# A change to a kernel

A Trainium2 kernel in raw Bass. Each change is traced through the code before it is run; then its result is given, and at the end why.

## The inputs

The reference program's inputs, by name, type and shape:

~~~text
x: float32 [4, 256, 256]
ctx_2048: float32 [4, 64, 256]
itok_BxS_0_1023: int32 [4, 256]
L0_xattn_ln_w: float32 [256]
L0_xattn_ln_b: float32 [256]
L0_xattn_wq: float32 [2048, 256]
L0_xattn_wq_scale: float32 []
L0_xattn_q_in_scale: float32 [256]
L0_xattn_wqx: float32 [2048, 256]
L0_xattn_wqx_scale: float32 []
L0_xattn_qx_in_scale: float32 [256]
L0_xattn_wk: float32 [1024, 256]
L0_xattn_wk_scale: float32 []
L0_xattn_k_in_scale: float32 [256]
L0_xattn_wv: float32 [1024, 256]
L0_xattn_wv_scale: float32 []
L0_xattn_v_in_scale: float32 [256]
L0_xattn_w_kv_x: float32 [2048, 256]
L0_xattn_qln_w: float32 [128]
L0_xattn_qln_b: float32 [128]
L0_xattn_kln_w: float32 [128]
L0_xattn_kln_b: float32 [128]
L0_xattn_qxln_w: float32 [128]
L0_xattn_qxln_b: float32 [128]
L0_xattn_kxln_w: float32 [128]
L0_xattn_kxln_b: float32 [128]
L0_xattn_wproj: float32 [256, 4096]
L0_xattn_proj_w_scale: float32 []
L0_xattn_proj_in_scale: float32 []
L0_xattn_proj_smooth: float32 [4096]
L0_ffn_gate_weight: float32 [32, 256]
L0_ffn_gate_up_proj: float32 [32, 192, 256]
L0_ffn_down_proj: float32 [32, 256, 96]
L0_ffn_similarity: float32 [32, 32]
L1_xattn_W_kvc: float32 [256, 64]
L1_xattn_W_dq: float32 [256, 96]
L1_xattn_W_uq: float32 [96, 2048]
L1_xattn_W_qr: float32 [96, 1024]
L1_xattn_W_uk: float32 [64, 2048]
L1_xattn_W_kr: float32 [64, 64]
L1_xattn_W_uv: float32 [64, 2048]
L1_xattn_W_o: float32 [2048, 256]
L1_ffn_wq_gate: int32 [704, 256]
L1_ffn_s_gate: float32 [704]
L1_ffn_wq_up: int32 [704, 256]
L1_ffn_s_up: float32 [704]
L1_ffn_wq_down: int32 [256, 704]
L1_ffn_s_down: float32 [256]
~~~

## The kernel

This version passes the check below. Parts that the changes do not touch are left out, as marked.

~~~python
from contextlib import ExitStack
import concourse.bass as bass
from concourse import mybir
import numpy as np
ALU = mybir.AluOpType
ACT = mybir.ActivationFunctionType
F32 = mybir.dt.float32
FR = mybir.dt.float32r
BF = mybir.dt.bfloat16
U16 = mybir.dt.uint16
U32 = mybir.dt.uint32
I32 = mybir.dt.int32
# ... lines 13 to 22 left out
NPRE = 7
# ... lines 24 to 26 left out
        self.sem = ctx.enter_context(nc.semaphore(name))
        self.at = {k: by * (i + 1) for i, k in enumerate(keys)}
class Once:
    def __init__(self, e, banks=None):
        self.e, self.banks, self.seen = e, banks, {}
    def wait_ge(self, sem, value):
        if self.seen.get(sem.name, 0) < value:
            self.e.wait_ge(sem, value)
            self.seen[sem.name] = value
    def filled(self, key):
        b, n = self.banks.ended[key]
        self.wait_ge(self.banks.full[b], n)
        return b
    def emptied(self, key):
        b, n = self.banks.at[key]
        self.wait_ge(self.banks.free[b], n)
class Steps:
    def __init__(self, sem):
        self.sem, self.n = sem, 0
    def up(self):
        self.n += 1
        return self.n
# ... lines 49 to 59 left out
def attention_order(do):
# ... lines 61 to 78 left out
    for n in range(len(units) + 5):
# ... lines 80 to 97 left out
            do("ln", 3)
        if s % 4 == 2 and gp < 3 and k == 2:
            do("kx", gp + 1)
        if s % 4 == 0 and 0 < s < STEPS and k == 2:
            do("kt", gp)
        if s % 4 == 0 and 0 < s < STEPS and k == 3:
            do("vx", gp)
        if s > 1 and k == 0:
            do("project", s - 2, 2)
            do("project", s - 2, 3)
        if s and k == 3:
            do("project", s - 1, 0)
            do("project", s - 1, 1)
        if s == STEPS and k == 1:
            do("keys")
        if s == STEPS and k == 4:
            do("project", s - 1, 2)
            do("project", s - 1, 3)
        if s > 13 and k == 4:
# ... lines 117 to 123 stand in the diff
    do("xs", 3)
    do("logits")
    for n, (j, h) in enumerate(EARLY):
        do("early", j, h)
        if n == 3:
            do("absorb")
        if n == 1:
            do("turn_oh")
        if n == 2:
            do("rows")
        if n == 10:
            do("turn_cw")
    for n in range(len(MOE) + 2):
        if n < len(MOE):
            do("weigh", *MOE[n])
        if n == len(MOE):
            do("outmix")
        if n >= 2:
            do("down", *MOE[n - 2])
# ... lines 143 to 145 left out
def late_order(do):
    for a, b in ((0, 1), (2, 3)):
        do("turn", a)
        do("turn", b)
        do("compress", a)
        do("compress", b)
        if a == 0:
            for part in range(2):
                do("queries", 0, part)
    for n in range(11):
        if n < 8:
            do("scores", n)
        if n % 2 and n > 2:
            do("values", (n - 3) // 2)
        for m in QUERIES.get(n, ()):
            do("queries", m // 2, m % 2)
        if n % 2 == 0 and n > 3:
            do("project", (n - 4) // 2)
        if 0 < n < 9:
            do("turn_p", n - 1)
        if n % 2 == 0 and n > 5:
            do("f_turn", (n - 6) // 2)
# ... lines 168 to 174 stand in the diff
        do("f_down", *FFN[n - 2])
class Banks:
    def __init__(self, nc, ctx):
        self.full = [ctx.enter_context(nc.semaphore(f"full{b}")) for b in range(8)]
        self.free = [ctx.enter_context(nc.semaphore(f"free{b}")) for b in range(8)]
        self.n, self.m = [0] * 8, [0] * 8
        self.at, self.ended = {}, {}
    def fill(self, key, b, counted=True):
        self.n[b] += 1
        self.m[b] += counted
        self.at[key], self.ended[key] = (b, self.n[b]), (b, self.m[b])
    def ring(self, keys, banks, counted=True):
        for i, key in enumerate(keys):
            self.fill(key, banks[i % len(banks)], counted)
def fills(order, kinds):
    out = []
    order(lambda kind, *a: out.extend(kinds.get(kind, lambda *a: [])(*a)))
    return out
def program(nc, A, out):
    ctx = ExitStack()
    with ctx:
# ... lines 196 to 199 left out
        def count(name, keys, by=1):
            return Count(nc, ctx, name, keys, by)
        PS = ctx.enter_context(nc.psum_tensor("PS", [128, 8, 512], F32))
        xt = sb("xt", [128, 8, 256], F32)
# ... lines 204 to 208 left out
        xn = sb("xn", [128, 8, 256], F32)
# ... lines 210 to 304 left out
        with c2:
            fsc = sb("f_sc", [128, 12 + 256], F32, c2)
# ... lines 307 to 317 left out
            fsg = [sb(f"f_sg{i}", [128, 512], F32, c2) for i in range(3)]
            fhh = [sb(f"f_hh{i}", [128, 512], FR, c2) for i in range(3)]
            fhl = [sb(f"f_hl{i}", [128, 512], FR, c2) for i in range(3)]
# ... lines 321 to 323 left out
        fdh, fdl = (flat(xq[z])[:, 0:1536].rearrange("p (j n) -> p j n", j=6) for z in (2, 3))
# ... lines 325 to 330 left out
        for key, b in ((("ln", 0), 3), (("ln", 1), 4), (("kx", 0), 5), (("vx", 0), 6), (("ln", 2), 7), (("ln", 3), 7)):
# ... lines 332 to 344 left out
        B.ring(fills(moe_order, {
            "xs": lambda bb: [("xs", bb)], "logits": lambda: ["lg"], "absorb": lambda: [("aw", z) for z in range(4)],
            "turn_oh": lambda: [("oh", 0), ("oh", 1)], "rows": lambda: [("rr", 0), ("rr", 1)],
            "turn_cw": lambda: ["cw"]}), (4, 5, 6, 7))
        for bb in range(4):
            B.fill(("y", bb), 4 + bb, False)
        late = fills(late_order, {
# ... lines 352 to 355 left out
            "f_turn": lambda bb: [("ft", bb)], "f_front": lambda j, h: [("fg", j, h), ("fu", j, h)]})
        rest = [key for key in late if key[0] not in ("fg", "fu", "lo", "ft")]
        for key in late:
            if key[0] in ("lo", "ft"):
                B.fill(key, 6 + (key[0] == "lo" or key == ("ft", 3)))
            elif key[0] in ("fg", "fu"):
                B.fill(key, 2 * (FFN.index(key[1:]) % 2) + (key[0] == "fu"))
            else:
                B.fill(key, rest.index(key) % 6)
        for bb in range(4):
            B.fill(("y2", bb), 4 + bb, False)
        full, free = B.full, B.free
# ... lines 368 to 370 left out
        projected = count("projected", sp4)
        maxed = count("maxed", normal)
        exped_x = count("exped_x", range(STEPS))
        normed = count("normed", units)
        rounded = count("rounded", [(s, z) for s in range(STEPS) for z in range(2)])
        centred = count("centred", range(4))
        prepared = sem("prepared")
        divided = count("divided", [u for u in QORDER if u[1] != 1])
        w_hi = count("w_hi", [(gp, 2 * PARTS[q] + i) for gp in range(4) for q in range(3) for i in range(2)])
        guessed, rooted = sem("guessed"), sem("rooted")
        quantised = count("quantised", QORDER)
        roots = count("roots", range(STEPS))
        roots_x = count("roots_x", range(4))
        scaled_q = count("scaled_q", [(s, h) for s in range(STEPS) for h in NORMED])
        scaled_x = count("scaled_x", range(4))
        w_lo = count("w_lo", [(0, j) for j in WORDER] + [(gp, j) for gp in range(1, 4) for j in WORDER[:3]])
        w_lo_d = count("w_lo_d", [(gp, j) for gp in range(1, 4) for j in WORDER[3:]])
        p_hi = count("p_hi", [(gp, p) for gp in range(4) for p in range(4)])
        p_lo = count("p_lo", [(gp, p) for gp in range(4) for p in range(4)])
        xn_m = count("xn_m", range(4))
        xs_hi = count("xs_hi", range(4))
# ... lines 392 to 394 left out
        gu_hi = count("gu_hi", range(24))
        gu_lo_p = count("gu_lo_p", range(13))
        gu_lo_d = count("gu_lo_d", range(13, 24))
        dn_lo = count("dn_lo", range(24))
        gate_hi, gate_lo, sim_zero, sim_ready = sem("gate_hi"), sem("gate_lo"), sem("sim_zero"), sem("sim_ready")
        exped_r, onehot, combined = sem("exped_r"), sem("onehot"), sem("combined")
        pairs = [(0, 0), (1, 0)] + EARLY
        multiplied_e = count("multiplied_e", pairs)
        h_hi = count("h_hi", MOE)
        h_lo = count("h_lo", MOE)
        downed = count("downed", MOE)
        xn_l = count("xn_l", range(2))
        f_lo = count("f_lo", range(9))
        masked = sem("masked")
        added = count("added", [(bb, p) for bb in range(4) for p in range(8)])
        maxed_l = count("maxed_l", range(8))
        exped_l = count("exped_l", range(8))
        scaled_l = count("scaled_l", range(8))
        xn_f = count("xn_f", range(4))
        ft_hi = count("ft_hi", range(4))
# ... lines 415 to 421 stand in the diff
        wst_keys += [("gu", j) for j in range(6)]
        wst_keys += [("gu", j) for j in range(6, 24)] + [("f", j) for j in range(9)]
        wst_n = {key: n for n, key in enumerate(wst_keys)}
        wst_in = [sem(f"wst_in{i}") for i in range(3)]
        dst_in = [sem(f"dst_in{i}") for i in range(2)]
        x_in = [sem(f"x_in{h}") for h in range(2)]
        w_in = [sem(f"w_in{j}") for j in range(6)]
        p_in = [sem(f"p_in{p}") for p in range(4)]
        id_in, ctx_in, vec_in = sem("id_in"), sem("ctx_in"), sem("vec_in")
        tb_in, q_in, r_in, router_in, sim_in = sem("tb_in"), sem("q_in"), sem("r_in"), sem("router_in"), sem("sim_in")
        wo_in, fsc_in, seg_in, stored = sem("wo_in"), sem("fsc_in"), sem("seg_in"), sem("stored")
        def staged(key):
            if key[:2] == ("w", 0):
                return (P + PT)[key[2]], w_in[key[2]], 16
            n = wst_n[key]
            return wst[n % 3], wst_in[n % 3], 16 * (n // 3 + 1)
        def consumed(key):
            kind = key[0]
            if kind == "kx":
                b, n = B.ended[key]
                return full[b], n
            if kind == "vx":
                b, n = B.ended[key]
# ... lines 445 to 454 left out
        def tensor(e):
# ... lines 456 to 461 left out
            def emptied(key):
                b, n = B.at[key]
                w.wait_ge(free[b], n)
            def kx(gp):
                src, landed, value = staged(("kx", gp))
# ... lines 467 to 469 left out
                for c in range(2):
                    for k in range(2):
                        t = e.matmul(PS[:, b, c * 256:(c + 1) * 256], ctxT[:, k, c * 128:(c + 1) * 128], src[:, k, :],
                                     start=(k == 0), stop=(k == 1))
                t.then_inc(full[b], 1)
            def vx_(gp):
                src, landed, value = staged(("vx", gp))
                w.wait_ge(landed, value)
                b = fill(("vx", gp))
                for c in range(2):
                    for k in range(2):
                        t = e.matmul(PS[:, b, c * 256:(c + 1) * 256], ctxT[:, k, c * 128:(c + 1) * 128], src[:, k, :],
                                     start=(k == 0), stop=(k == 1))
                t.then_inc(full[b], 1)
            def ln(h):
# ... lines 485 to 487 left out
                for k in range(2):
                    for c in range(2):
                        o = k * 256 + c * 128
                        t = e.transpose(PS[:, b, o:o + 128], xn[:, 2 * h + c, k * 128:(k + 1) * 128], idf[:, :])
# ... lines 492 to 511 left out
            def p2(s, j):
# ... lines 513 to 515 left out
                for hh in range(2):
                    for ci in range(2):
                        o, h = hh * 256 + ci * 128, 2 * j + hh
# ... lines 519 to 554 left out
            def values(s, k):
# ... lines 556 to 565 left out
                else:
# ... lines 567 to 569 left out
                    for g in range(2):
                        for h, b in enumerate(banks):
                            rows = slice(64 * h, 64 * h + 64)
                            t = e.matmul(PS[:, b, g * 256:(g + 1) * 256], vx[rows, bb, g * 128:(g + 1) * 128],
                                         PT[(5 * s + k) % 4][rows, g, :], start=True, stop=True)
# ... lines 575 to 612 left out
            def turn_rows(b, bb):
                for k in range(2):
                    for ci in range(2):
                        o = k * 256 + ci * 128
                        t = e.transpose(PS[:, b, o:o + 128], xn[:, 2 * bb + ci, k * 128:(k + 1) * 128], idf[:, :])
# ... lines 618 to 665 left out
            def rows():
                w.wait_ge(sim_ready, 1)
                for z in range(2):
                    b = fill(("rr", z))
                    emptied(("oh", z))
                    for c in range(4 * z, 4 * z + 4):
                        t = e.matmul(PS[:, b, c % 4 * 128:c % 4 * 128 + 128], OT[:, c, :], bd[:], start=True, stop=True)
                    t.then_inc(full[b], 1)
            def turn_cw():
                b = fill("cw")
                w.wait_ge(combined, 1)
                w.wait_ge(router_in, 64)
                pb = PS[0:96, b, :].bitcast(BF)
                for c in range(8):
                    t = e.transpose(pb[:, c * 128:(c + 1) * 128], c3[:, c, :], idb[:, :])
                t.then_inc(full[b], 1)
            def weigh(j, h):
                if j >= NPRE:
                    early(j, h)
                b = fill(("c", j, h))
# ... lines 686 to 697 stand in the diff
                if j == 0:
                    for bb in (2 * h, 2 * h + 1):
                        fill(("y", bb))
                w.wait_ge(h_hi.sem, h_hi.at[j, h])
                w.wait_ge(h_lo.sem, h_lo.at[j, h])
                w.wait_ge(dn_lo.sem, dn_lo.at[j])
                back(h, mhh[n % 3], mhl[n % 3], dn_of(j), j == 0, j == 23).then_inc(downed.sem, 1)
            def outmix():
                w.wait_ge(wo_in, 32)
                for z in range(4):
                    b = fill(("bp", z))
                    for o in range(2):
                        for p in (2 * z, 2 * z + 1):
                            t = e.matmul(PS[64 * o:64 * o + 64, b, p % 2 * 256:p % 2 * 256 + 256], wuv[:, 2 * p + o, :],
                                         wo[:, 2 * p + o, :], start=True, stop=True)
                    t.then_inc(full[b], 1)
            def keymix():
                for z in range(8):
                    b = fill(("km", z))
# ... lines 717 to 720 left out
            experts = {"early": early, "xs": xs, "logits": logits, "absorb": absorb, "turn_oh": turn_oh, "rows": rows,
# ... lines 722 to 742 left out
            def scores2(c):
                bb, cc = c // 2, c % 2 * 128
# ... lines 745 to 748 left out
                for z in range(2):
# ... lines 750 to 753 left out
                    for p in range(4 * z, 4 * z + 4):
                        t = e.matmul(PS[:, b, p % 4 * 128:p % 4 * 128 + 128], QR[bb % 2][:, p, cc:cc + 128],
# ... lines 756 to 782 left out
                t.then_inc(full[b], 1)
            def f_turn(bb):
                b = fill(("ft", bb))
                w.wait_ge(xn_f.sem, xn_f.at[bb])
                turn_rows(b, bb)
            def f_front(j, h):
                w.wait_ge(f_lo.sem, f_lo.at[j])
                for bb in (2 * h, 2 * h + 1):
                    emptied(("ft", bb))
                W = [a[:, j, :].rearrange("p (g k m) -> p g k m", g=2, k=2) for a in (fh, fl)]
                for gu in range(2):
                    b = fill((("fg", "fu")[gu], j, h))
                    front(W, h, gu, b)
            def f_down(j, h):
                n = FFN.index((j, h))
                if j == 0:
                    for bb in (2 * h, 2 * h + 1):
                        fill(("y2", bb))
# ... lines 801 to 807 stand in the diff
        def scalar(e):
            w = Once(e, B)
            ac = Steps(sem("scalar_steps"))
            def copy(dst, src):
                return e.activation(dst, src, ACT.Copy)
            for o, n in ((vec, "vec"), (sca, "sca"), (ln8, "ln8"), (smo, "smo")):
                e.dma_start(o[:], A[n]).then_inc(vec_in, 16)
            e.dma_start(idf[:], A["idf"]).then_inc(id_in, 16)
            e.dma_start(ctxT[:], A["ctxT"].rearrange("(k p) t -> p k t", p=128)).then_inc(ctx_in, 16)
            def load_w(gp, j):
                src, landed, value = staged(("w", gp, j))
                s, o = (0, 0, 1, 1, 2, 3)[j], slice(j * 256, (j + 1) * 256)
                scale = [vec[:, 4 + 2 * s + k:5 + 2 * s + k] for k in range(2)]
                w.wait_ge(landed, value)
                w.wait_ge(vec_in, 64)
                if gp:
                    w.filled(("p1", gp - 1, 7, j // 2))
                if gp or j < 4:
                    for k in range(2):
                        t = e.activation(WH[:, k, o], src[:, k, :], ACT.Copy, scale=scale[k])
                    t.then_inc(w_hi.sem, 1)
                else:
                    for k in range(2):
                        t = e.activation(src[:, k, :], src[:, k, :], ACT.Copy, scale=scale[k])
                    t.then_inc(ac.sem, 1)
                    w.wait_ge(ac.sem, ac.up())
                    copy(WH[:, :, o], src[:]).then_inc(w_hi.sem, 1)
            def centre(h):
                w.wait_ge(rooted, 1)
                for c in (2 * h, 2 * h + 1):
                    t = e.activation(xn[:, c, :], xt[:, c, :], ACT.Identity, scale=rs[:, c:c + 1], bias=nmr[:, c:c + 1])
# ... lines 839 to 852 left out
            def take_kx(gp):
# ... lines 854 to 856 left out
                copy(flat(kraw), PS[:, b, :]).then_inc(free[b], 1)
            def take_vx(gp):
# ... lines 859 to 863 left out
                for z in range(2):
                    for o in (0, 64):
                        t = copy(v[o:o + 64, :, z, :], ps[64 * z:64 * z + 64])
# ... lines 867 to 913 left out
            def take_turn(s, k):
                b = w.filled(("turn", s, k))
                pt_used(5 * s + k - 4)
                copy(flat(PT[(5 * s + k) % 4]), PS[:, b, :]).then_inc(free[b], 1)
# ... lines 918 to 936 left out
            def load_p(gp, p):
# ... lines 938 to 941 left out
                copy(PH[:, two, :].rearrange("p a b -> p (a b)"), pst[p]).then_inc(p_hi.sem, 1)
            def load_gu(j):
                src, landed, value = staged(("gu", j))
# ... lines 945 to 951 left out
                copy(flat(WH)[:, o:o + 512], flat(src)).then_inc(gu_hi.sem, 1)
            def split_x(bb):
                b = w.filled(("xs", bb))
                w.filled(("p1", 3, 7, PARTS[-1]))
                copy(xq[0][:, :, bb * 256:(bb + 1) * 256],
                     PS[:, b, :].rearrange("p (k t) -> p k t", k=2)).then_inc(xs_hi.sem, 1)
            def take_keys():
                w.wait_ge(p_lo.sem, p_lo.at[3, 2])
                b = w.filled("kc")
                copy(KA[0:64, :], PS[0:64, b, 0:256]).then_inc(free[b], 1)
                b = w.filled("bk")
                w.wait_ge(zeroed, 1)
                for o in (0, 64):
                    t = copy(BDK[o:o + 64, :, o:o + 64], PS[o:o + 64, b, 0:256].rearrange("p (a c) -> p a c", a=4))
                t.then_inc(free[b], 1)
                b = w.filled("kr")
                copy(flat(kt), PS[:, b, :]).then_inc(free[b], 1)
                w.wait_ge(turned_k, 1)
                k23 = K2[:].rearrange("p (a t) -> p a t", a=4)
                for o in (0, 64):
                    copy(KZ[o:o + 64, :, o // 64, :], k23[o:o + 64]).then_inc(keys_in, 1)
# ... lines 973 to 1064 left out
            def early(j, h):
                n = pairs.index((j, h))
# ... lines 1067 to 1071 left out
                copy(msg[n % 2][:], PS[:, b, :]).then_inc(free[b], 1)
# ... lines 1073 to 1076 left out
            copy(flat(gh), gst[:]).then_inc(gate_hi, 1)
            w.emptied("lg")
            e.activation(pr[:], pr[:], ACT.Exp).then_inc(exped_r, 1)
            for n, (j, h) in enumerate(EARLY):
# ... lines 1081 to 1083 left out
                if n == 3:
                    for z in range(4):
                        b = w.filled(("aw", z))
                        copy(AT[:, 4 * z:4 * z + 4, :], PS[0:64, b, 0:384].rearrange("p (h c) -> p h c", h=4)).then_inc(free[b], 1)
                if n == 1:
                    for z in range(2):
                        b = w.filled(("oh", z))
                        copy(OT[:, 4 * z:4 * z + 4, :].rearrange("p a b -> p (a b)"), PS[:, b, :]).then_inc(free[b], 1)
                if n == 2:
                    for z in range(2):
                        b = w.filled(("rr", z))
                        copy(RR[:, 4 * z:4 * z + 4, :].rearrange("p a b -> p (a b)"), PS[:, b, :]).then_inc(free[b], 1)
                if n == 10:
                    b = w.filled("cw")
                    copy(cwT[:], PS[0:96, b, :].bitcast(BF)).then_inc(free[b], 1)
            def split_h(n):
                j, h = MOE[n]
                src = msg[n % 3][:] if j >= NPRE else pre[2 * j + h]
# ... lines 1102 to 1104 left out
                copy(mhh[n % 3][:], src).then_inc(h_hi.sem, 1)
# ... lines 1106 to 1124 left out
            for z in range(4):
                b = w.filled(("bp", z))
                copy(Bp[:, 2 * z:2 * z + 2, :].rearrange("p a b -> p (a b)"), PS[:, b, :]).then_inc(free[b], 1)
            w.wait_ge(combined, 1)
            for z in range(8):
                b = w.filled(("km", z))
                copy(KM[0:96, :, 2 * z:2 * z + 2, :].rearrange("p b h t -> p h b t"),
# ... lines 1132 to 1134 left out
            def take_lt(bb):
                b = w.filled(("lt", bb))
                copy(x2T[:, :, bb * 256:(bb + 1) * 256], PS[:, b, :].rearrange("p (k t) -> p k t", k=2)).then_inc(free[b], 1)
            def take_qc(bb):
                b = w.filled(("qc", bb))
                copy(qcT[:, bb * 256:(bb + 1) * 256], PS[0:96, b, 0:256]).then_inc(free[b], 1)
# ... lines 1141 to 1146 left out
            def take_lp(c):
# ... lines 1148 to 1150 left out
                for z in range(2):
                    b = w.filled(("lp", c, z))
                    copy(PT1[:, 4 * z:4 * z + 4, c % 2 * 128:c % 2 * 128 + 128],
                         PS[:, b, :].rearrange("p (a t) -> p a t", a=4)).then_inc(free[b], 1)
            def take_lv(bb):
                w.filled(("qc", 3))
                if bb:
                    w.filled(("lo", bb - 1))
                for z in range(4):
                    b = w.filled(("lv", bb, z))
                    copy(CT[:, 2 * z:2 * z + 2, :].rearrange("p a b -> p (a b)"), PS[:, b, :]).then_inc(free[b], 1)
            def split_f(bb):
                b = w.filled(("ft", bb))
                copy(xq[0][:, :, bb * 256:(bb + 1) * 256],
                     PS[:, b, :].rearrange("p (k t) -> p k t", k=2)).then_inc(ft_hi.sem, 1)
            for a in (0, 2):
                take_lt(a)
                take_lt(a + 1)
                take_qc(a)
                take_qc(a + 1)
            def gate_f(n):
                j, h = FFN[n]
                b = w.filled(("fg", j, h))
                w.wait_ge(fsc_in, 16)
# ... lines 1175 to 1180 stand in the diff
                if n < 8:
# ... lines 1182 to 1200 stand in the diff
            split_g(len(FFN) - 1)
        def vector(e):
            w = Once(e, B)
            dv = Steps(sem("vector_start"))
            def rsqrt_begin(v, y, signal):
                e.tensor_scalar(v, v, EPS, None, ALU.add).then_inc(dv.sem, 1)
                t = dv.up()
                yield
                w.wait_ge(dv.sem, t)
                e.tensor_scalar(y.bitcast(I32), v.bitcast(I32), 1, None, ALU.logical_shift_right).then_inc(dv.sem, 1)
                t = dv.up()
                yield
                w.wait_ge(dv.sem, t)
                e.tensor_scalar(y.bitcast(I32), y.bitcast(I32), -1.0, float(0x5F3759DF), ALU.mult, ALU.add).then_inc(signal, 1)
                yield
            def ln_steps(bb, n, signal):
                cs, b2 = range(2 * bb, 2 * bb + 2 * n), slice(2 * bb, 2 * bb + 2 * n)
                for c in cs:
                    e.bn_stats(st[:, c, :], xt[:, c, :]).then_inc(dv.sem, 1)
# ... lines 1220 to 1232 left out
                for c in cs:
                    i = e.tensor_scalar(xn[:, c, :], xt[:, c, :], mv[:, c, 0:1], rs[:, c:c + 1], ALU.subtract, ALU.mult)
# ... lines 1235 to 1237 left out
            def quant(y, tmpF, tmpT, dst, signal):
# ... lines 1239 to 1251 left out
                e.tensor_tensor(tmpT, y, tmpF, ALU.add).then_inc(dv.sem, 1)
# ... lines 1253 to 1257 left out
            def ln_first():
                w.wait_ge(x_in[0], 16)
                for c in range(2):
                    e.bn_stats(st[:, c, :], xt[:, c, :]).then_inc(dv.sem, 1)
# ... lines 1262 to 1269 left out
                for c in range(2):
                    t = e.tensor_scalar(xn[:, c, :], xt[:, c, :], mv[:, c, 0:1], rs[:, c:c + 1], ALU.subtract, ALU.mult)
                t.then_inc(centred.sem, 1)
            def ln_rest():
                cs = range(2, 8)
                w.wait_ge(x_in[1], 16)
                for c in cs:
                    e.bn_stats(st[:, c, :], xt[:, c, :]).then_inc(dv.sem, 1)
# ... lines 1278 to 1291 left out
            def ln_guess(b2, signal):
                v, y = mv[:, b2, 1], rs[:, b2]
                e.tensor_scalar(v, v, 1.0 + EPS, EPS * EPS, ALU.mult, ALU.add).then_inc(dv.sem, 1)
# ... lines 1295 to 1301 left out
                e.tensor_scalar(y.bitcast(I32), y.bitcast(I32), -1.0, float(0x5F3759DF), ALU.mult, ALU.add).then_inc(signal, 1)
                yield
            def newton(v, y, m, t):
                for _ in range(3):
# ... lines 1306 to 1314 left out
                    e.scalar_tensor_tensor(y, m, 1.5, y, ALU.add, ALU.mult).then_inc(dv.sem, 1)
# ... lines 1316 to 1340 left out
            def begin_q(s):
# ... lines 1342 to 1350 left out
                e.tensor_tensor(v, six[:, :, 2], six[:, :, 5], ALU.add).then_inc(dv.sem, 1)
# ... lines 1352 to 1358 left out
                e.tensor_scalar(v, v, 1.0 / 128, EPS, ALU.mult, ALU.add).then_inc(dv.sem, 1)
                t_v = dv.up()
                yield
                e.tensor_tensor(m, six[:, :, 1], six[:, :, 4], ALU.add).then_inc(dv.sem, 1)
# ... lines 1363 to 1365 left out
                e.scalar_tensor_tensor(v, dmq[:], 0.25, v, ALU.mult, ALU.add).then_inc(dv.sem, 1)
# ... lines 1367 to 1373 left out
                e.tensor_scalar(y.bitcast(I32), y.bitcast(I32), -1.0, float(0x5F3759DF), ALU.mult, ALU.add).then_inc(roots.sem, 1)
# ... lines 1375 to 1390 left out
            def maxima(s, k):
# ... lines 1392 to 1398 left out
                else:
# ... lines 1400 to 1405 left out
                    e.tensor_tensor(p3, ps3, m[:, 0, :].unsqueeze(2).to_broadcast([128, 8, 64]),
                                    ALU.subtract).then_inc(free[b], 1)
            def norm(s, k):
                P_, m = P[k], sm[k]
                if k < 4:
# ... lines 1411 to 1413 left out
                    e.tensor_tensor(P_[:], P_[:], m[:, 2, 0:2].unsqueeze(2).to_broadcast([128, 2, 256]),
                                    ALU.mult).then_inc(normed.sem, 1)
                else:
                    p3 = flat(P_).rearrange("p (j t) -> p j t", t=64)
                    w.wait_ge(exped_x.sem, exped_x.at[s])
                    e.tensor_reduce(m[:, 1, :], p3, X, ALU.add).then_inc(dv.sem, 1)
# ... lines 1420 to 1422 left out
                    e.tensor_tensor(p3, p3, m[:, 2, :].unsqueeze(2).to_broadcast([128, 8, 64]),
# ... lines 1424 to 1436 left out
            def load_w(gp, j):
                src = staged(("w", gp, j))[0]
# ... lines 1439 to 1441 left out
                for k in range(2):
                    t = e.scalar_tensor_tensor(WL[:, k, o], src[:, k, :], vec[:, 4 + 2 * z + k:5 + 2 * z + k],
                                               WH[:, k, o].bitcast(F32), ALU.mult, ALU.subtract)
                t.then_inc(w_lo_d.sem, 1)
            def add_o(s):
                bb = s % 4
                xv = xt[:, 2 * bb:2 * bb + 2, :].rearrange("p a b -> p (a b)")
# ... lines 1449 to 1452 left out
                e.scalar_tensor_tensor(xv, PS[:, b, :], sproj[:, 0:1], xv, ALU.mult, ALU.add).then_inc(free[b], 1)
# ... lines 1454 to 1466 left out
            e.tensor_tensor(sw[:], ivec[:], vec[:, 0:2].unsqueeze(1).to_broadcast([128, 4, 2]), ALU.mult)
            e.tensor_tensor(sb_[:], ivec[:], vec[:, 2:4].unsqueeze(1).to_broadcast([128, 4, 2]), ALU.mult).then_inc(prepared, 1)
# ... lines 1469 to 1545 left out
            e.tensor_tensor(bd[:], bd[:], tmp[0][:, 0:128], ALU.add).then_inc(dv.sem, 1)
            w.wait_ge(dv.sem, dv.up())
            e.tensor_tensor(bd[:], bd[:], idf[:, :], ALU.add).then_inc(sim_ready, 1)
            iota, i48 = cst[:, 0:32], cst[:, 32:36]
            up = lambda ap, n: ap.unsqueeze(2).to_broadcast([128, ap.shape[1], n])
# ... lines 1551 to 1556 left out
            e.tensor_reduce(s8[:], pr[:], X, ALU.add).then_inc(dv.sem, 1)
# ... lines 1558 to 1573 left out
            e.tensor_tensor(OH[:], up(i8f[:], 32), iota.unsqueeze(1).to_broadcast([128, 64, 32]), ALU.is_equal).then_inc(onehot, 1)
            e.tensor_reduce(s8[:], v8[:], X, ALU.add).then_inc(dv.sem, 1)
# ... lines 1576 to 1584 left out
            for c in range(8):
# ... lines 1586 to 1588 left out
                e.tensor_tensor(tmp[c % 2][:].rearrange("p (j i e) -> p j i e", j=4, i=4),
                                RR[:, c, :].rearrange("p (j e) -> p j e", j=4).unsqueeze(2).to_broadcast([128, 4, 4, 32]),
                                OH[:, c * 8:c * 8 + 4, :].unsqueeze(1).to_broadcast([128, 4, 4, 32]), ALU.mult).then_inc(dv.sem, 1)
                w.wait_ge(dv.sem, dv.up())
                e.tensor_reduce(cand[:, c * 4:c * 4 + 4, :].rearrange("p a b -> p (a b)"),
                                tmp[c % 2][:].rearrange("p (q e) -> p q e", e=32), X, ALU.add).then_inc(dv.sem, 1)
# ... lines 1595 to 1598 left out
            i4b = i48.unsqueeze(1).to_broadcast([128, 32, 4])
# ... lines 1600 to 1617 left out
            e.tensor_reduce(ac_[:], e4[:].rearrange("p (c j) i -> p c i j", j=4), X, ALU.add).then_inc(dv.sem, 1)
            w.wait_ge(dv.sem, dv.up())
            e.tensor_tensor(co[:, :, 0:4], v8[:, :, 0:4], ac_[:], ALU.add).then_inc(dv.sem, 1)
# ... lines 1621 to 1623 left out
            e.tensor_reduce(cw[:], OH[:].rearrange("p (c r) e -> p c e r", r=8), X, ALU.add).then_inc(dv.sem, 1)
# ... lines 1625 to 1632 left out
            def times(j, h, n):
                if j >= NPRE:
                    src = msg[n % 3][:]
                    w.emptied(("g", j, h))
                    b = w.filled(("u", j, h))
                    e.tensor_tensor(src, src, PS[:, b, :], ALU.mult).then_inc(free[b], 1)
                    w.emptied(("u", j, h))
                else:
                    src = pre[2 * j + h]
                    w.wait_ge(multiplied_e.sem, multiplied_e.at[j, h])
                b = w.filled(("c", j, h))
                e.tensor_tensor(src, src, PS[:, b, :], ALU.mult).then_inc(free[b], 1)
            def split_h(n):
                j, h = MOE[n]
                src = msg[n % 3][:] if j >= NPRE else pre[2 * j + h]
                w.emptied(("c", j, h))
                w.wait_ge(h_hi.sem, h_hi.at[j, h])
                e.tensor_tensor(mhl[n % 3][:], src, mhh[n % 3][:].bitcast(F32), ALU.subtract).then_inc(h_lo.sem, 1)
            def load_gu(j):
                src, landed, value = staged(("gu", j))
                o = slice(j % 6 * 512, j % 6 * 512 + 512)
                w.wait_ge(gu_hi.sem, gu_hi.at[j])
                e.tensor_tensor(flat(WL)[:, o], flat(src), flat(WH)[:, o].bitcast(F32), ALU.subtract).then_inc(gu_lo_d.sem, 1)
            def settle(h):
                for bb in (2 * h, 2 * h + 1):
                    xv = xt[:, 2 * bb:2 * bb + 2, :].rearrange("p a b -> p (a b)")
                    w.wait_ge(downed.sem, downed.at[23, h])
                    e.tensor_tensor(xv, PS[:, 4 + bb, :], xv, ALU.add).then_inc(free[4 + bb], 1)
# ... lines 1661 to 1665 left out
            for n in range(len(MOE) + 1):
# ... lines 1667 to 1673 left out
                if n >= MOE.index((23, 0)) + 2 and n < len(MOE):
# ... lines 1675 to 1684 left out
            e.tensor_tensor(dd, segf[:].unsqueeze(2).to_broadcast([128, 8, 64]),
                            tb_[:, 640:704].unsqueeze(1).to_broadcast([128, 8, 64]), ALU.subtract).then_inc(dv.sem, 1)
# ... lines 1687 to 1691 left out
            e.tensor_scalar(mk[:], mk[:], NEG, -NEG, ALU.mult, ALU.add).then_inc(masked, 1)
# ... lines 1693 to 1699 left out
            def soft(c):
# ... lines 1701 to 1705 left out
                for z in range(2):
                    b = w.filled(("ls", c, z))
                    e.scalar_tensor_tensor(S[i][:, z * 512:(z + 1) * 512].rearrange("p (h t) -> p h t", h=8),
                                           PS[:, b, :].rearrange("p (h t) -> p h t", h=8),
                                           float(1.0 / np.sqrt(np.float32(192.0))),
                                           mk[:, c, :].unsqueeze(1).to_broadcast([128, 8, 64]), ALU.mult, ALU.add).then_inc(free[b], 1)
# ... lines 1712 to 1714 left out
            def scale(c):
# ... lines 1716 to 1718 left out
                e.tensor_reduce(s16[i][:, 1, :], s3, X, ALU.add).then_inc(dv.sem, 1)
# ... lines 1720 to 1722 left out
                e.tensor_tensor(s3, s3, s16[i][:, 1, :].unsqueeze(2).to_broadcast([128, 16, 64]),
                                ALU.mult).then_inc(scaled_l.sem, 1)
            def add_l(bb):
                xv = xt[:, 2 * bb:2 * bb + 2, :].rearrange("p a b -> p (a b)")
                b = w.filled(("lo", bb))
                e.tensor_tensor(xv, PS[:, b, :], xv, ALU.add).then_inc(free[b], 1)
                w.emptied(("lo", bb))
                w.emptied(("qc", bb))
                weave(ln_steps(bb, 1, xn_f.sem))
            def split_f(bb):
                b = B.at["ft", bb][0]
                cols = slice(bb * 256, (bb + 1) * 256)
                w.wait_ge(ft_hi.sem, ft_hi.at[bb])
                e.tensor_tensor(xq[1][:, :, cols], PS[:, b, :].rearrange("p (k t) -> p k t", k=2),
                                xq[0][:, :, cols].bitcast(F32), ALU.subtract).then_inc(free[b], 1)
            for part in range(2):
                turn_q(0, part)
            def gate_f(n):
                j, h = FFN[n]
                w.emptied(("fg", j, h))
                w.wait_ge(fsc_in, 16)
                b = w.filled(("fu", j, h))
                e.scalar_tensor_tensor(fsg[n % 3][:], PS[:, b, :], fsc[:, 6 + j:7 + j], fsg[n % 3][:],
                                       ALU.mult, ALU.mult).then_inc(free[b], 1)
            def split_g(n):
                j, h = FFN[n]
                w.emptied(("fu", j, h))
# ... lines 1750 to 1787 stand in the diff
            def load_w(gp, j):
                src = staged(("w", gp, j))[0]
                s, o = (0, 0, 1, 1, 2, 3)[j], slice(j * 256, (j + 1) * 256)
                w.wait_ge(w_hi.sem, w_hi.at[gp, j])
                if gp or j < 4:
                    for k in range(2):
                        t = e.tensor_scalar(src[:, k, :], src[:, k, :], vec[:, 4 + 2 * s + k:5 + 2 * s + k], 1.0, ALU.mult, ALU.mult)
                    t.then_inc(po.sem, 1)
                    w.wait_ge(po.sem, po.up())
                e.tensor_tensor(WL[:, :, o], src[:], WH[:, :, o].bitcast(F32), ALU.subtract).then_inc(w_lo.sem, 1)
            def newton(v, y, n):
                for _ in range(3):
                    e.tensor_tensor(n, y, y, ALU.mult).then_inc(po.sem, 1)
                    w.wait_ge(po.sem, po.up())
                    e.tensor_tensor(n, n, v, ALU.mult).then_inc(po.sem, 1)
                    w.wait_ge(po.sem, po.up())
                    e.tensor_scalar(n, n, -0.5, 1.5, ALU.mult, ALU.add).then_inc(po.sem, 1)
                    w.wait_ge(po.sem, po.up())
                    e.tensor_tensor(y, y, n, ALU.mult).then_inc(po.sem, 1)
                    w.wait_ge(po.sem, po.up())
            def norm_x(gp):
                w.wait_ge(roots_x.sem, roots_x.at[gp])
                newton(mvk[:, :, 1], rsk[:, :], ntq[:, 0:4])
                e.tensor_scalar(mvk[:, :, 0], mvk[:, :, 0], -1.0, 1.0, ALU.mult, ALU.mult).then_inc(po.sem, 1)
                w.wait_ge(po.sem, po.up())
                for i in range(4):
                    v = kraw[:, i // 2, (i % 2) * 128:(i % 2 + 1) * 128]
                    t = e.tensor_scalar(v, v, mvk[:, i, 0:1], rsk[:, i:i + 1], ALU.add, ALU.mult)
                t.then_inc(scaled_x.sem, 1)
            def norm_q(s):
# ... lines 1818 to 1820 left out
                e.tensor_scalar(mvq[:, par, :, 0], mvq[:, par, :, 0], -0.5, 1.0, ALU.mult, ALU.mult).then_inc(po.sem, 1)
                w.wait_ge(po.sem, po.up())
                for h in NORMED:
                    for ci in range(2):
                        v = raw[:, (2 * s + ci) % 4, h * 128:(h + 1) * 128]
                        n = ci * 10 + h
                        t = e.tensor_scalar(v, v, mvq[:, par, n, 0:1], rsq[:, par, n:n + 1], ALU.add, ALU.mult)
                    t.then_inc(scaled_q.sem, 1)
            def load_gu(j):
                src, landed, value = staged(("gu", j))
                o = slice(j % 6 * 512, j % 6 * 512 + 512)
                w.wait_ge(gu_hi.sem, gu_hi.at[j])
                e.tensor_tensor(flat(WL)[:, o], flat(src), flat(WH)[:, o].bitcast(F32), ALU.subtract).then_inc(gu_lo_p.sem, 1)
            def load_dn(j):
                hi, lo = dn_of(j)
                src = dst_[j % 2][:]
# ... lines 1837 to 1841 left out
                e.tensor_scalar(hi, src, 1.0, 1.0, ALU.mult, ALU.mult).then_inc(po.sem, 1)
                w.wait_ge(po.sem, po.up())
                e.tensor_tensor(lo, src, hi.bitcast(F32), ALU.subtract).then_inc(dn_lo.sem, 1)
# ... lines 1845 to 1852 left out
            for s in range(STEPS + 1):
# ... lines 1854 to 1858 left out
                for k in range(5):
                    if s == STEPS and k == 1:
                        w.wait_ge(tb_in, 64)
                        w.emptied("kr")
                        for z in range(2):
                            v = kt[:, z, :].rearrange("p (a t) -> p a t", a=4)
                            t = e.tensor_tensor(v, v, tb_[:, 512 + 64 * z:576 + 64 * z].unsqueeze(1).to_broadcast([128, 4, 64]),
                                                ALU.mult)
                        t.then_inc(po.sem, 1)
                        w.wait_ge(po.sem, po.up())
                        e.tensor_tensor(K2[:], kt[:, 0, :], kt[:, 1, :], ALU.add).then_inc(turned_k, 1)
# ... lines 1870 to 1882 left out
            w.emptied(("o", STEPS - 1))
            for n, (j, h) in enumerate(pairs):
                w.emptied(("g", j, h))
                w.emptied(("u", j, h))
                v = pre[2 * j + h]
                e.tensor_tensor(v, v, msg[n % 2][:], ALU.mult).then_inc(multiplied_e.sem, 1)
                if n > 1 and h == 1:
                    load_gu(j + 6)
            for j in range(16):
                load_dn(j + 8)
            def load_f(j):
                src, landed, value = staged(("f", j))
                if j < 6:
                    hi, lo = fh[:, j, :], fl[:, j, :]
                else:
                    q2 = slice(2 * (j - 6), 2 * (j - 6) + 2)
                    hi, lo = (z[:, q2, :].rearrange("p a b -> p (a b)") for z in (fdh, fdl))
                wf = flat(src)
# ... lines 1901 to 1906 stand in the diff
            def add_q(bb, part):
                if bb > 1:
                    w.filled(("ls", 2 * bb - 3, 1))
                for p in range(4 * part, 4 * part + 4):
                    n = 8 * bb + p
                    w.emptied(("qr", bb, p))
                    e.tensor_tensor(QR[bb % 2][:, p, :], tq[n % 3][:, 0:256], tq[n % 3][:, 256:512],
                                    ALU.add).then_inc(added.sem, 1)
            w.wait_ge(downed.sem, downed.at[MOE[-1]])
            w.filled(("bp", 3))
            for part in range(2):
                add_q(0, part)
            for n in range(5):
                for m in QUERIES[n]:
                    add_q(m // 2, m % 2)
                for j in FPIECES[n]:
                    load_f(j)
        def sync(e):
            w = Once(e, B)
            xin = A["x"].rearrange("(c p) d -> p c d", p=128)
            e.dma_start(xt[:, 0:2, :], xin[:, 0:2, :]).then_inc(x_in[0], 16)
# ... lines 1928 to 1956 left out
            e.dma_start(xt[:, 2:8, :], xin[:, 2:8, :]).then_inc(x_in[1], 16)
# ... lines 1958 to 1992 left out
            for o, n in ((gst, "gate"), (cst, "cst"), (idb, "idb"), (sel, "sel")):
                e.dma_start(o[:], A[n]).then_inc(router_in, 16)
            w.wait_ge(sim_zero, 1)
            for j in range(4):
                e.dma_start(bd[32 * j:32 * j + 32, 32 * j:32 * j + 32], A["sim"]).then_inc(sim_in, 16)
            for o, n in ((wuq[:], "wuq"), (wuk[:], "wuk")):
                e.dma_start(o, A[n]).then_inc(q_in, 16)
            for j in range(6, 13):
                stage(("gu", j))
            for n, (j, h) in enumerate(MOE):
                if h == 1 and NPRE <= j < 18:
                    stage(("gu", j + 6))
                if n > 1 and MOE[n - 2][1] == 1 and MOE[n - 2][0] < 16:
                    stage_dn(MOE[n - 2][0] + 8)
            w.filled(("bp", 3))
            w.emptied(("y", 3))
            e.dma_start(fsc[:], A["fsc"]).then_inc(fsc_in, 16)
            e.dma_start(seg[:], A["seg"]).then_inc(seg_in, 16)
# ... lines 2011 to 2020 stand in the diff
            sync(e)
        @block.scalar
        def _(e):
            scalar(e)
        @block.vector
        def _(e):
            vector(e)
        @block.tensor
        def _(e):
            tensor(e)
        @block.gpsimd
        def _(e):
            gpsimd(e)
def layout(v):
    f = np.ascontiguousarray
    g = {k: np.asarray(a) for k, a in v.items()}
    o = {}
    o["x"] = f(g["x"].reshape(1024, 256))
# ... lines 2039 to 2085 left out
    F = "L1_ffn_"
# ... lines 2087 to 2095 left out
    o["fsc"] = f(np.concatenate([sc.reshape(12, 128).T, np.tile(g[F + "s_down"][None], (128, 1))], axis=1))
# ... lines 2097 to 2108 left out
~~~

## The check

Each version is built for the chip and then run in the instruction-level simulator with its race detector on. The run must end, and the outputs must be finite and agree with the reference within bounds. A version can fail by a data race, a semaphore race, a deadlock, NaN or inf, wrong values, a read of memory that it has not written, or a refusal by the build. The simulator fills memory that was never written with NaN and refuses most reads of bytes that still belong to an earlier tile.

## Change 1, to the kernel above

~~~diff
--- before.py
+++ after.py
@@ -117,7 +117,7 @@
             do("xs", s - 14)
 MOE = [(j, h) for j in range(21) for h in range(2)] + [(j, h) for h in range(2) for j in range(21, 24)]
 EARLY = [(0, 1), (1, 1)] + [(j, h) for j in range(2, NPRE) for h in range(2)]
-FFN = [(j, h) for h in range(2) for j in range(4)] + [(j, h) for j in range(4, 6) for h in range(2)]
+FFN = [(j, h) for h in range(2) for j in range(6)]
 def moe_order(do):
     do("early", 0, 0)
     do("early", 1, 0)
@@ -168,7 +168,7 @@
         if n > 8:
             do("f_front", *FFN[n - 9])
     for n in range(2, len(FFN) + 2):
-        if n == 3:
+        if n == 5:
             do("f_turn", 3)
         if n < len(FFN):
             do("f_front", *FFN[n])
@@ -415,7 +415,8 @@
         f_hi = count("f_hi", FFN)
         f_low = count("f_low", FFN)
         downed_f = count("downed_f", FFN)
-        done = count("done", range(4))
+        done = count("done", [0, 1] + [("rows", ch) for ch in range(4, 8)])
+        ended = count("ended", range(4, 8))
         wst_keys = [("kx", 0), ("vx", 0)]
         for gp in range(1, 4):
             wst_keys += [("w", gp, j) for j in WORDER] + [("kx", gp), ("vx", gp)]
@@ -686,12 +687,14 @@
                 emptied("cw")
                 e.matmul(PS[:, b, :], sel[:, j * 128:(j + 1) * 128], cwT[:, h * 512:(h + 1) * 512],
                          start=True, stop=True).then_inc(full[b], 1)
-            def back(h, hh, hl, D, first, last):
+            def back(h, hh, hl, D, first, last, each=None):
                 for cc in range(4):
                     ch = 4 * h + cc
                     for p, (a, wi) in enumerate(((hh, 0), (hh, 1), (hl, 0))):
                         t = e.matmul(PS[:, 4 + ch // 2, ch % 2 * 256:ch % 2 * 256 + 256], a[:, cc * 128:(cc + 1) * 128], D[wi],
                                      start=(first and p == 0 and ch % 2 == 0), stop=(last and p == 2), skip_group_check=True)
+                    if each:
+                        t.then_inc(each.sem, 1)
                 return t
             def down(j, h):
                 n = MOE.index((j, h))
@@ -801,7 +804,10 @@
                 w.wait_ge(f_hi.sem, f_hi.at[j, h])
                 w.wait_ge(f_low.sem, f_low.at[j, h])
                 w.wait_ge(f_lo.sem, f_lo.at[6 + j // 2])
-                back(h, fhh[n % 3], fhl[n % 3], (fdh[:, j, :], fdl[:, j, :]), j == 0, j == 5).then_inc(downed_f.sem, 1)
+                if (j, h) == FFN[-1]:
+                    back(h, fhh[n % 3], fhl[n % 3], (fdh[:, j, :], fdl[:, j, :]), False, True, ended)
+                else:
+                    back(h, fhh[n % 3], fhl[n % 3], (fdh[:, j, :], fdl[:, j, :]), j == 0, j == 5).then_inc(downed_f.sem, 1)
             late = {"turn": turn2, "compress": compress, "queries": queries, "scores": scores2, "turn_p": turn_p,
                     "values": values2, "project": project2, "f_turn": f_turn, "f_front": f_front, "f_down": f_down}
             late_order(lambda kind, *a: late[kind](*a))
@@ -1175,6 +1181,12 @@
                 if n > 2:
                     w.wait_ge(downed_f.sem, downed_f.at[FFN[n - 3]])
                 e.activation(fsg[n % 3][:], PS[:, b, :], ACT.Silu, scale=fsc[:, j:j + 1]).then_inc(free[b], 1)
+            def split_g(n):
+                j, h = FFN[n]
+                w.emptied(("fu", j, h))
+                if n > 2:
+                    w.wait_ge(downed_f.sem, downed_f.at[FFN[n - 3]])
+                copy(fhh[n % 3][:], fsg[n % 3][:]).then_inc(f_hi.sem, 1)
             for n in range(11):
                 if n % 2 and n > 2:
                     take_lv((n - 3) // 2)
@@ -1182,19 +1194,14 @@
                     exps2(n)
                 if 0 < n < 9:
                     take_lp(n - 1)
+                if n == 10:
+                    split_g(0)
                 if n % 2 == 0 and n > 5:
                     split_f((n - 6) // 2)
                 if n > 8:
                     gate_f(n - 9)
-            def split_g(n):
-                j, h = FFN[n]
-                w.emptied(("fu", j, h))
-                if n > 2:
-                    w.wait_ge(downed_f.sem, downed_f.at[FFN[n - 3]])
-                copy(fhh[n % 3][:], fsg[n % 3][:]).then_inc(f_hi.sem, 1)
-            split_g(0)
             for n in range(2, len(FFN)):
-                if n == 3:
+                if n == 5:
                     split_f(3)
                 gate_f(n)
                 split_g(n - 1)
@@ -1750,38 +1757,42 @@
                 w.wait_ge(f_hi.sem, f_hi.at[j, h])
                 e.tensor_tensor(fhl[n % 3][:], fsg[n % 3][:], fhh[n % 3][:].bitcast(F32), ALU.subtract).then_inc(f_low.sem, 1)
             def finish(bb):
-                xv, nv = xt[:, 2 * bb:2 * bb + 2, :], xn[:, 2 * bb:2 * bb + 2, :]
-                w.wait_ge(downed_f.sem, downed_f.at[5, bb // 2])
-                e.tensor_tensor(nv, PS[:, 4 + bb, :].rearrange("p (a b) -> p a b", a=2),
-                                fsc[:, 12:268].unsqueeze(1).to_broadcast([128, 2, 256]), ALU.mult).then_inc(free[4 + bb], 1)
-                w.emptied(("y2", bb))
-                e.tensor_tensor(xv, xv, nv, ALU.add).then_inc(done.sem, 1)
+                xv = xt[:, 2 * bb:2 * bb + 2, :].rearrange("p a b -> p (a b)")
+                w.wait_ge(downed_f.sem, downed_f.at[5, 0])
+                e.tensor_tensor(xv, PS[:, 4 + bb, :], xv, ALU.add).then_inc(done.sem, 1)
+            def finish_rows(ch):
+                w.wait_ge(ended.sem, ended.at[ch])
+                e.tensor_tensor(xt[:, ch, :], PS[:, 4 + ch // 2, ch % 2 * 256:ch % 2 * 256 + 256], xt[:, ch, :],
+                                ALU.add).then_inc(done.sem, 1)
             for n in range(11):
                 if n < 8:
                     soft(n)
                 for m in QUERIES.get(n, ()):
                     turn_q(m // 2, m % 2)
+                if n in (5, 7):
+                    add_l((n - 5) // 2)
                 if n < 8:
                     scale(n)
-                if n % 2 and n > 4:
-                    add_l((n - 5) // 2)
+                if n == 9:
+                    add_l(2)
+                if n == 10:
+                    split_g(0)
                 if n % 2 == 0 and n > 5:
                     split_f((n - 6) // 2)
+                if n == 10:
+                    add_l(3)
                 if n > 8:
                     gate_f(n - 9)
-            split_g(0)
-            add_l(3)
             for n in range(2, len(FFN) + 1):
-                if n == 3:
+                if n == 5:
                     split_f(3)
                 if n < len(FFN):
                     gate_f(n)
                 split_g(n - 1)
-                if n == FFN.index((5, 0)) + 2:
-                    finish(0)
-                    finish(1)
-            finish(2)
-            finish(3)
+                if n in (8, 9):
+                    finish(n - 8)
+            for ch in range(4, 8):
+                finish_rows(ch)
         def gpsimd(e):
             w = Once(e, B)
             po = Steps(sem("gpsimd_steps"))
@@ -1901,6 +1912,10 @@
                 w.wait_ge(landed, value)
                 e.tensor_scalar(wf, wf.bitcast(I32), -128.0, 1.0, ALU.add, ALU.mult).then_inc(po.sem, 1)
                 w.wait_ge(po.sem, po.up())
+                if j > 5:
+                    w.wait_ge(fsc_in, 16)
+                    e.tensor_tensor(src[:], src[:], fsc[:, 12:268].unsqueeze(1).to_broadcast([128, 2, 256]), ALU.mult).then_inc(po.sem, 1)
+                    w.wait_ge(po.sem, po.up())
                 e.tensor_scalar(hi, wf, 1.0, 1.0, ALU.mult, ALU.mult).then_inc(po.sem, 1)
                 w.wait_ge(po.sem, po.up())
                 e.tensor_tensor(lo, wf, hi.bitcast(F32), ALU.subtract).then_inc(f_lo.sem, 1)
@@ -2011,10 +2026,10 @@
             for j in range(9):
                 stage(("f", j))
             xo = out.rearrange("(c p) d -> p c d", p=128)
-            for h in range(2):
-                w.wait_ge(done.sem, done.at[2 * h + 1])
-                e.dma_start(xo[:, 4 * h:4 * h + 4, :], xt[:, 4 * h:4 * h + 4, :]).then_inc(stored, 16)
-            w.wait_ge(stored, 32)
+            for key, a, b in ((1, 0, 4), (("rows", 5), 4, 6), (("rows", 7), 6, 8)):
+                w.wait_ge(done.sem, done.at[key])
+                e.dma_start(xo[:, a:b, :], xt[:, a:b, :]).then_inc(stored, 16)
+            w.wait_ge(stored, 48)
         block = ctx.enter_context(nc.Block())
         @block.sync
         def _(e):
~~~

### Trace

1. Hunks, in order.
 - `FFN`: now `h`-major, (0..5,0) then (0..5,1), 12 entries. Touches `fg`/`fu` banks 0-3 and the counts over `FFN`.
 - `late_order`: `f_turn 3` moves from n==3 to n==5 (bank 7).
 - Counts: `done` has keys 0, 1 and rows 4..7 (values 1..6); `ended` is new, keys 4..7 (values 1..4).
 - `back`: optional increment after each 128-row chunk `ch`, on the third matmul.
 - `f_down`: the last entry (5,1) signals `ended` four times and not `downed_f`.
 - scalar: `split_g` is defined earlier, `split_g(0)` moves into n==10, `split_f(3)` to n==5.
 - vector: `finish` becomes one add for bb 0,1; `finish_rows(ch)` is new; `add_l`, `split_g(0)` and `split_f(3)` move.
 - gpsimd `load_f`: for j>5 multiplies by `fsc[:, 12:268]`.
 - sync: three stores, `stored` 48.

2. Does the new order break bank turns? `fg`/`fu` use `2 * (FFN.index % 2)`, so entry 0 has banks 0,1 and entry 1 has 2,3, and so on to entry 11. `late` is rebuilt from the same order. `ft 3` is in bank 7 after all four `lo`; `y2` is filled last on banks 4-7. The PE issues `f_turn(3)` at n=5 and `f_down(0,1)` (entry 6) at n=8, which fills banks 6,7 after `ft 2` and `ft 3`. The order of fills matches the order of issue.

3. Could the FFN loop deadlock? At n=5 the PE has issued f_down of entries 0..2 (n=2,3,4). The scalar `gate_f(5)` waits for `downed_f.at[FFN[2]]`=3, issued at PE n=4, which needs `f_low` of entry 2, from vector n=3. `f_front(0,1)` at n=6 needs `ft 2` and `ft 3` emptied; both `split_f(3)` calls are at n=5, ahead of `gate_f(6)`. At the end, `gate_f(11)` waits for FFN[8], that is 9, and still gets a normal increment. The missing twelfth `downed_f` increment has no printed waiter. This closes.

4. The moved pieces at n=10. Scalar `split_g(0)` waits for `fu` of entry 0, emptied by vector `gate_f(0)` at n=9. Vector `split_g(0)` waits for `f_hi` 1 from that scalar step, then `split_f(2)` waits for scalar `split_f(2)`, which follows. `add_l(3)` waits for `lo 3`, which the PE issues at n=10 before `f_turn(2)`. `add_l(0)` before `scale(5)` needs PE `project(0)` at n=4, ahead of `scores(5)`; `add_l(1)` needs n=6, ahead of `scores(7)`. No cycle appears. Waits inside `weave` and `ln_steps` are partly left out.

5. Is the scale moved into the weights correct? `fsc` columns 12:268 hold `s_down` per output column, and a j>5 piece fills two rows `q2` of 256 columns, so [128,2,256] matches `src`. The old `finish` multiplied the sum by the same columns; the product distributes. `hi` and `lo` are both taken from the scaled `wf`, and `back` uses hh·hi, hh·lo and hl·hi. `w.wait_ge(fsc_in, 16)` covers the DMA, which sync issues before staging `f`. The neighbouring writes to `wf` are closed by `po` waits. Both operands are SBUF, so GpSimd may read them.

6. Accumulation flags. For h=0, `first` at (0,0) opens banks 4,5; for h=1, (0,1) opens 6,7. Within one bank only the even `ch` has start, and the odd `ch` finds clear bits and overwrites. (5,1) passes first False, last True. Sums stay right.

7. `finish(0)` and `finish(1)` run at n=8 and 9, waiting for `downed_f` 6, that is (5,0). After that the PE writes only banks 0-3 and 6,7, while the reads are in banks 4,5. The removed `emptied(("y2"))` guarded the `nv` reread, which is gone. `xt` was settled by `w.emptied(("lo", bb))` in `add_l`. Closed by those lines.

8. `finish_rows(4)`: what orders it against the rest of the last `back`? The call for (5,1) issues ch=4 (bank `4 + 4 // 2` = 6, columns 0:256), then ch=5 (bank 6, columns 256:512), ch=6 (bank 7, 0:256), ch=7 (bank 7, 256:512). `ended` rises to 1 after the third matmul of ch 4. Vector waits `ended.at[4]` = 1, then reads `PS[:, 6, 0:256]` on all 128 partitions. The PE has no wait between ch 4 and ch 5 and goes straight on with three matmuls into bank 6, columns 256:512, on all 128 partitions.

9. Do disjoint columns save it? The bytes differ. The Trainium skill's PSUM page, however, states that a TensorE write and a VectorE read of one bank × quadrant at once are an error even at disjoint columns, and that guarding goes by bank × quadrant, not by address. All four quadrants are shared here. The order needed is `ended` ≥ 2 before reading bank 6, and line `w.wait_ge(ended.sem, ended.at[ch])` asks only for 1. Vector has split (5,1) before this and has nothing left to do, so it stands at the wait and starts while ch 5 is streaming.

10. The same holds at ch=6: `ended` 3 releases a read of bank 7 while ch 7 writes bank 7. `finish_rows(5)` reads bank 6 after 2, when the PE is in bank 7; `finish_rows(7)` waits for 4. Two of the four reads are therefore exposed.

11. Stores: `done.at[1]`=2, rows 5 → 4, rows 7 → 6; one engine makes all increments in order, and each store covers finished rows. `stored` 48 is three times 16. No semaphore race there.

12. Weighing: order, counts, scale and flags close on printed lines. The unordered PE write and vector read in bank 6, then bank 7, is the one open fault, and it is there on every schedule since no wait separates them. The forecast is a PSUM bank conflict at `finish_rows(4)`; the remaining doubt is whether the race detector goes by bank or only by bytes.

Verdict before the run: it fails with a data race (chance of passing: 27 in 100).

### Result

The version failed with a data race.

~~~text
PsumBankConflict: PSUM bank conflict (core 0): DVE READ(PS) and the earlier PE WRITE(PS) both use PSUM bank 6, partitions 0-31, and nothing orders them: the earlier instruction is PE instruction #4142 and engine DVE is only synchronized with PE instructions through #4139.
Prior Instruction I-10844 :  PE Matmult out=[dt.float32@PS_set+3328:[[4096, 128], [1, 256]]] in=[dt.float32r@xq2_set+1280:[[2048, 128], [1, 256]], dt.float32r@f_hl2_set+128:[[512, 128], [1, 128]]] start_tensor_calc=False stop_tensor_calc=True tile_size=(128, 128) tile_position=(0, 0)  update:S[ended]++1
Current Instruction I-5464 : DVE TensorTensor wait:S[ended]>=1 out=[dt.float32@xt_set+1024:[[2048, 128], [1, 256]]] in=[dt.float32@PS_set+3072:[[4096, 128], [1, 256]], dt.float32@xt_set+1024:[[2048, 128], [1, 256]]] op=AluOpType.add  update:S[done]++1
~~~

## Trying a fix

Steps 8 to 10 found this. `S[ended]>=1` is the wait of `finish_rows(4)`; its PE instruction #4139 closes ch 4, while #4142, at +3328, is the third matmul of ch 5. Both use bank 6. Waiting at the odd chunk's count mends bank 7 as well.

~~~diff
--- before.py
+++ after.py
@@ -1762,5 +1762,5 @@
                 e.tensor_tensor(xv, PS[:, 4 + bb, :], xv, ALU.add).then_inc(done.sem, 1)
             def finish_rows(ch):
-                w.wait_ge(ended.sem, ended.at[ch])
+                w.wait_ge(ended.sem, ended.at[ch | 1])
                 e.tensor_tensor(xt[:, ch, :], PS[:, 4 + ch // 2, ch % 2 * 256:ch % 2 * 256 + 256], xt[:, ch, :],
                                 ALU.add).then_inc(done.sem, 1)
~~~

With `ch | 1`, chunks 4 and 5 wait for `ended` 2 and chunks 6 and 7 for 4, so each bank is read only after its last matmul. The four increments do not depend on the reads, so no deadlock arises, and counts and stores are unchanged. The PE may still write bank 7 while bank 6 is read, which is allowed. What remains is a second fault behind the first, likely in lines left out. Chance of passing: 90 in 100.

The patched version passed the check.

The run confirms that waiting for both chunks of a bank closes the reported conflict, and the check found no second fault behind it, as the forecast had feared; the patched version was not run on a chip. The patch cures the fault in banks 6 and 7 alike. It gives up only the reads of chunks 4 and 6 beside the matmuls of chunks 5 and 7. The bank 6 adds may still overlap the bank 7 matmuls, and the separate stores stay.

## Why change 1 failed

The deciding rule is the one on the Trainium skill's PSUM page: order two engines by bank × quadrant, not by address. Before the change, `downed_f.at[5, bb // 2]` protected these reads, since it was raised only after the whole `back` call. On a chip the harm would come where the accesses overlap (not run): the page gives `PSUM_COLLISION` and wrong data for colliding reads.

The trace in hindsight. The verdict before the run was right. Steps 8 and 9 decided it, and both hold. The doubt in step 12, whether the detector goes by bank or only by bytes, is settled: it goes by bank, since the reported columns are disjoint. Step 10's second exposed read, bank 7 at `finish_rows(6)`, follows from the code by the same arithmetic. The failing run stopped before it, and the patched version closes it with the same line, so no run tested it alone. Step 4 rested in part on left-out lines of `weave` and `ln_steps`, and said so.

To carry over. When a completion signal is split into smaller pieces so that PSUM can be read earlier, check every matmul into the bank × quadrant being read, not only those that write the columns being read: each must be ordered before the read, as by the signal waited for, or after it.
